# A change to a kernel

A Trainium2 kernel in raw Bass. Each change is traced through the code before it is run; then its result is given, and at the end why.

## The inputs

From the reference program:

~~~python
kernel_name = 'mk_dlrm_tower_d1_rec_r8_602d09'
~~~

The reference program's inputs, by name, type and shape:

~~~text
dense_ctx: float32 [512, 16]
ids: int32 [512, 27]
tbl_0: float32 [125000, 128]
tbl_1: float32 [1000, 128]
tbl_2: float32 [12500, 128]
tbl_3: float32 [12500, 128]
tbl_4: float32 [1250, 128]
tbl_5: float32 [12500, 128]
tbl_6: float32 [12500, 128]
tbl_7: float32 [12500, 128]
tbl_8: float32 [1250, 128]
tbl_9: float32 [12500, 128]
tbl_10: float32 [12500, 128]
tbl_11: float32 [12500, 128]
tbl_12: float32 [1000, 128]
tbl_13: float32 [1000, 128]
tbl_14: float32 [1250, 128]
tbl_15: float32 [1000, 128]
tbl_16: float32 [12500, 128]
tbl_17: float32 [1000, 128]
tbl_18: float32 [1250, 128]
tbl_19: float32 [1000, 128]
tbl_20: float32 [1000, 128]
tbl_21: float32 [1000, 128]
tbl_22: float32 [1000, 128]
tbl_23: float32 [1000, 128]
tbl_24: float32 [1000, 128]
tbl_25: float32 [1000, 128]
tbl_26: float32 [1000, 128]
W_top1: float32 [367, 512]
b_top1: float32 [512]
W_top2: float32 [512, 256]
b_top2: float32 [256]
W_top3: float32 [256, 1]
~~~

## The kernel

This version passes the check below.

~~~python
from contextlib import ExitStack
import numpy as np
import concourse.bass as bass
from concourse import mybir
P = 128
T = 4
B = T * P
F = 27
RING = F - 1
HALF = RING // 2
COLS = HALF + 1
DENSE = 16
H1, H2 = 512, 256
N1, N2 = H1 // P, H2 // P
KT = 4
LAST_K = 96
HOT = 11
CH = 8
PAIR = 2
ONEHOTS = 5
RAWS = 3
SPLITS = 4
PER = 4
GB = 8
SLOTS = 32
WARM = 4
V = [125000, 1000, 12500, 12500, 1250, 12500, 12500, 12500, 1250, 12500, 12500, 12500, 1000,
     1000, 1250, 1000, 12500, 1000, 1250, 1000, 1000, 1000, 1000, 1000, 1000, 1000, 1000]
ROWS = 1000
HOT_F = [f for f in range(F) if V[f] == ROWS][:HOT]
GAT_F = [f for f in range(F) if f not in HOT_F]
ORDER = GAT_F + HOT_F
NG = len(GAT_F)
GG = [list(range(a, min(a + PER, NG))) for a in range(0, NG, PER)]
PAIRS = [list(range(a, min(a + PAIR, HOT))) for a in range(0, HOT, PAIR)]
F32 = mybir.dt.float32
F32R = mybir.dt.float32r
I32 = mybir.dt.int32
I16 = mybir.dt.int16
U32 = mybir.dt.uint32
ALU = mybir.AluOpType
ACT = mybir.ActivationFunctionType
STEPS = """
    hot 0 0, hot 0 1, turn 0 0, hot 1 0, hot 1 1, turn 0 1, hot 2 0, turn 0 2, hot 2 1, turn 0 3,
    hot 3 0, turn 1 0, hot 3 1, turn 1 1, hot 4 0, hot 4 1, turn 1 2, hot 5 0, hot 5 1,
    dots 0 0, dots 0 1, turn 1 3, l1 0, dots 1 0, dots 1 1, l2 0, l3 0, turn 2 0, l1 1, turn 2 1, l2 1, l3 1,
    turn 2 2, turn 2 3, dots 2 0, dots 2 1, turn 3 0, l1 2, turn 3 1, l2 2, l3 2, turn 3 2, turn 3 3,
    dots 3 0, dots 3 1, l1 3, l2 3, l3 3"""
STEPS = [(x.split()[0], *map(int, x.split()[1:])) for x in STEPS.split(",")]
TURNS = [x[1:] for x in STEPS if x[0] == "turn"]
def build(nc, ids, ids_hot, hot_rows, tables, dense, w1, w2, wb, consts, take_c, out):
    with ExitStack() as ctx:
        def sb(name, shape, dt=F32):
            return ctx.enter_context(nc.sbuf_tensor(name, shape, dt))
        def sem(name):
            return ctx.enter_context(nc.semaphore(name))
        ids_sb = sb("ids_sb", [P, T * F], I32)
        csb = sb("csb", [P, P + CH])
        mask = sb("mask", [P, HALF], I32)
        warm = sb("warm", [P, 512])
        idsb = sb("idsb", [P, HOT, B], I16)
        raw = sb("raw", [P, RAWS, CH * P])
        hi = sb("hi", [P, SPLITS, CH * P], F32R)
        lo = sb("lo", [P, SPLITS, CH * P], F32R)
        onehot = sb("onehot", [P, ONEHOTS, PAIR * B], F32R)
        E = sb("E", [P, T, NG, P])
        eT = sb("eT", [P, B, SLOTS])
        G = sb("G", [P, KT, B])
        w1_sb = sb("w1_sb", [P, KT, H1])
        w2_sb = sb("w2_sb", [P, N1, H2])
        wb_sb = sb("wb_sb", [P, 2 * N2])
        h1 = sb("h1", [P, 2, H1])
        h2 = sb("h2", [P, 2, H2])
        y = sb("y", [P, T])
        ident = csb[:, 0:P]
        ps = ctx.enter_context(nc.psum_tensor("ps", [P, 8, 512], F32))
        TURN, DOTS, L1, L2 = 2, 4, 0, 1
        ids_in, const_in, dense_in, w_in = sem("ids_in"), sem("const_in"), sem("dense_in"), sem("w_in")
        idsb_in = [sem(f"idsb_in{b}") for b in range(len(PAIRS))]
        raw_in = [sem(f"raw_in{k}") for k in range(HOT)]
        gathered = {(t, g): sem(f"gathered{t}_{g}") for t in range(T) for g in range(len(GG))}
        warm_set, G_zero, pad_set = sem("warm_set"), sem("G_zero"), sem("pad_set")
        hi_done, lo_done = sem("hi_done"), sem("lo_done")
        onehot_done, onehot_used = sem("onehot_done"), sem("onehot_used")
        hot_out = sem("hot_out")
        turn_done, turn_out = sem("turn_done"), sem("turn_out")
        dots_done, base_out, dots_out = sem("dots_done"), sem("base_out"), sem("dots_out")
        l1_done, l1_out = sem("l1_done"), sem("l1_out")
        l2_done, l2_out = sem("l2_done"), sem("l2_out")
        l3_done, l3_out, stored = sem("l3_done"), sem("l3_out"), sem("stored")
        block = ctx.enter_context(nc.Block())
        def hot_bank(b, j):
            return 4 * (b % 2) + j
        def dots_bank(t, w):
            return DOTS + 2 * w
        def spread(t, w, s, first, n):
            b0 = dots_bank(t, w)
            src = ps[32 * s:32 * s + F, b0:b0 + 2, 0:GB * 2 * F].rearrange("p b (g r j) -> p r j b g", r=2, j=F)
            return src[:, s % 2, first:first + 4 * (n - 1) + 1:4, :, :]
        def place(t, w, s, m, n):
            c0 = t * P + 32 * s + 2 * GB * w
            return G[32 * m:32 * m + F, 0:n, c0:c0 + 2 * GB].rearrange("p k (b g) -> p k b g", b=2)
        @block.sync
        def _(sp):
            sp.dma_start(ids_sb[:, :], ids).then_inc(ids_in, 16)
            sp.dma_start(raw[:, 0, :], hot_rows[:, 0, :]).then_inc(raw_in[0], 16)
            sp.dma_start(idsb[:, 0:PAIR, :], ids_hot[:, 0:PAIR, :].to_broadcast([P, PAIR, B])).then_inc(idsb_in[0], 16)
            sp.dma_start(raw[:, 1, :], hot_rows[:, 1, :]).then_inc(raw_in[1], 16)
            for b in range(1, len(PAIRS)):
                k0, k1 = PAIRS[b][0], PAIRS[b][-1] + 1
                sp.dma_start(idsb[:, k0:k1, :],
                             ids_hot[:, k0:k1, :].to_broadcast([P, k1 - k0, B])).then_inc(idsb_in[b], 16)
                for k in PAIRS[b]:
                    if k >= RAWS:
                        sp.wait_ge(lo_done, k - RAWS + 1)
                    sp.dma_start(raw[:, k % RAWS, :], hot_rows[:, k, :]).then_inc(raw_in[k], 16)
                if b == 2:
                    sp.wait_ge(G_zero, 1)
                    sp.dma_start(G[64:64 + DENSE + 1, KT - 1, :], dense).then_inc(dense_in, 16)
                    sp.dma_start(w1_sb[:, :, :], w1).then_inc(w_in, 16)
                    sp.dma_start(w2_sb[:, :, :], w2.rearrange("(k p) n -> p k n", p=P)).then_inc(w_in, 16)
                    sp.dma_start(wb_sb[:, :], wb).then_inc(w_in, 16)
                    sp.dma_start(mask[:, :], take_c).then_inc(w_in, 16)
            sp.wait_ge(l3_out, T)
            sp.dma_start(out.rearrange("(p t) f -> p (t f)", t=T), y[:, :]).then_inc(stored, 16)
            sp.wait_ge(stored, 16)
        @block.gpsimd
        def _(pool):
            pool.memset(warm[:, :], 0.0).then_inc(warm_set, 1)
            pool.wait_ge(ids_in, 16)
            for t in range(T):
                for g, slots in enumerate(GG):
                    for slot in slots:
                        f = ORDER[slot]
                        pool.indirect_dma_start(
                            out=E[:, t, slot, :], out_offset=None, in_=tables[f],
                            in_offset=bass.IndirectOffsetOnAxis(
                                ap=ids_sb[:, t * F + f:t * F + f + 1].bitcast(U32), axis=0),
                        ).then_inc(gathered[t, g], 16)
        @block.tensor
        def _(pe):
            def hot(b, half):
                if half == 0 and b >= 2:
                    pe.wait_ge(hot_out, PAIR * (b - 1))
                for c in range(half * CH // 2, (half + 1) * CH // 2):
                    u = CH * b + c
                    pe.wait_ge(onehot_done, u + 1)
                    for j, k in enumerate(PAIRS[b]):
                        if c == 0:
                            pe.wait_ge(lo_done, k + 1)
                        rows = slice(c * P, (c + 1) * P)
                        cols = onehot[:, u % ONEHOTS, j * B:(j + 1) * B]
                        acc = ps[:, hot_bank(b, j), :]
                        pe.matmul(acc, hi[:, k % SPLITS, rows], cols, start=(c == 0), stop=False)
                        mm = pe.matmul(acc, lo[:, k % SPLITS, rows], cols, start=False, stop=(c == CH - 1))
                    mm.then_inc(onehot_used, 1)
            def turn(t, g):
                i = TURNS.index((t, g))
                pe.wait_ge(gathered[t, g], 16 * len(GG[g]))
                if i >= 2:
                    pe.wait_ge(turn_out, i - 1)
                for q, slot in enumerate(GG[g]):
                    mm = pe.transpose(ps[:, TURN + i % 2, q * P:(q + 1) * P], E[:, t, slot, :], ident)
                mm.then_inc(turn_done, 1)
            def dots(t, w):
                if w == 0:
                    pe.wait_ge(turn_out, TURNS.index((t, len(GG) - 1)) + 1)
                    if t == 0:
                        pe.wait_ge(hot_out, HOT)
                        pe.wait_ge(pad_set, 1)
                if t:
                    pe.wait_ge(dots_out, 4 * (2 * (t - 1) + w + 1))
                for g in range(2 * GB):
                    at = (g % GB) * 2 * F
                    for h in range(2):
                        c = t * P + 64 * h + 2 * (2 * GB * w + g)
                        mm = pe.matmul(ps[64 * h:64 * h + 64, dots_bank(t, w) + g // GB, at:at + 2 * F],
                                       eT[:, c:c + 2, :].rearrange("p s f -> p (s f)"), eT[:, c:c + 2, 0:F], start=True, stop=True)
                mm.then_inc(dots_done, 1)
            def layer1(t):
                if t == 0:
                    pe.wait_ge(w_in, 64)
                    pe.wait_ge(dense_in, 16)
                else:
                    pe.wait_ge(l1_out, t)
                pe.wait_ge(dots_out, 8 * (t + 1))
                for n in range(N1):
                    for k in range(KT):
                        rows = LAST_K if k == KT - 1 else P
                        mm = pe.matmul(ps[:, L1, n * P:(n + 1) * P], w1_sb[0:rows, k, n * P:(n + 1) * P],
                                       G[0:rows, k, t * P:(t + 1) * P], start=(n == 0 and k == 0),
                                       stop=(k == KT - 1), skip_group_check=True)
                mm.then_inc(l1_done, 1)
            def layer2(t):
                if t:
                    pe.wait_ge(l3_out, t)
                pe.wait_ge(l1_out, t + 1)
                for n in range(N2):
                    for k in range(N1):
                        mm = pe.matmul(ps[:, L2, n * P:(n + 1) * P], w2_sb[:, k, n * P:(n + 1) * P],
                                       h1[:, t % 2, k * P:(k + 1) * P], start=(n == 0 and k == 0),
                                       stop=(k == N1 - 1), skip_group_check=True)
                mm.then_inc(l2_done, 1)
            def layer3(t):
                pe.wait_ge(l2_out, t + 1)
                for k in range(N2):
                    mm = pe.matmul(ps[:, L2, H2:H2 + 1], h2[:, t % 2, k * P:(k + 1) * P],
                                   wb_sb[:, N2 + k:N2 + k + 1], start=(k == 0), stop=(k == N2 - 1))
                mm.then_inc(l3_done, 1)
            pe.wait_ge(warm_set, 1)
            for _ in range(WARM):
                pe.matmul(ps[:, 7, :], warm[:, 0:P], warm[:, :], start=True, stop=True)
            pe.wait_ge(const_in, 16)
            for kind, *x in STEPS:
                if kind == "hot":
                    hot(*x)
                elif kind == "turn":
                    turn(*x)
                elif kind == "dots":
                    dots(*x)
                elif kind == "l1":
                    layer1(*x)
                elif kind == "l2":
                    layer2(*x)
                else:
                    layer3(*x)
        @block.vector
        def _(dve):
            def low(k):
                dve.wait_ge(hi_done, k + 1)
                dve.tensor_tensor(lo[:, k % SPLITS, :], raw[:, k % RAWS, :],
                                  hi[:, k % SPLITS, :].bitcast(F32), ALU.subtract).then_inc(lo_done, 1)
            def columns(b, c):
                u, n = CH * b + c, len(PAIRS[b]) * B
                if c == 0:
                    dve.wait_ge(idsb_in[b], 16)
                if u >= ONEHOTS:
                    dve.wait_ge(onehot_used, u - ONEHOTS + 1)
                k0 = PAIRS[b][0]
                dve.tensor_scalar(onehot[:, u % ONEHOTS, 0:n],
                                  idsb[:, k0:k0 + len(PAIRS[b]), :].rearrange("p k s -> p (k s)"),
                                  csb[:, P + c:P + c + 1], None, ALU.is_equal).then_inc(onehot_done, 1)
            dve.memset(eT[:, :, F:], 0.0).then_inc(pad_set, 1)
            dve.wait_ge(const_in, 16)
            for b in range(len(PAIRS)):
                for c in range(CH):
                    columns(b, c)
                    if b == 0 and c < len(PAIRS[0]):
                        low(PAIRS[0][c])
                    if b == 0 and c == 3:
                        dve.memset(G[:, :, :], 0.0).then_inc(G_zero, 1)
                    if b + 1 < len(PAIRS) and c in (4, 6) and (c - 4) // 2 < len(PAIRS[b + 1]):
                        low(PAIRS[b + 1][(c - 4) // 2])
            dve.wait_ge(w_in, 64)
            for t in range(T):
                for w in range(2):
                    for s in range(4):
                        dve.wait_ge(base_out, 4 * (2 * t + w) + s + 1)
                        for m in range(4):
                            n = 4 if m == 0 else 3
                            op = dve.copy_predicated(
                                place(t, w, s, m, n),
                                mask[32 * m:32 * m + F, m:m + 4 * (n - 1) + 1:4].unsqueeze(2).unsqueeze(3)
                                .to_broadcast([F, n, 2, GB]), spread(t, w, s, m, n))
                        op.then_inc(dots_out, 1)
        @block.scalar
        def _(act):
            act.dma_start(csb[:, :], consts).then_inc(const_in, 16)
            def high(k):
                act.wait_ge(raw_in[k], 16)
                if k >= SPLITS:
                    act.wait_ge(onehot_used, CH * ((k - SPLITS) // PAIR + 1))
                act.copy(hi[:, k % SPLITS, :], raw[:, k % RAWS, :]).then_inc(hi_done, 1)
            for k in range(SPLITS):
                high(k)
            for kind, a, b in ((*x, 0, 0)[:3] for x in STEPS):
                if kind == "hot" and b == 1:
                    act.wait_ge(onehot_used, CH * (a + 1))
                    for j, k in enumerate(PAIRS[a]):
                        act.copy(eT[:, :, NG + k], ps[:, hot_bank(a, j), :]).then_inc(hot_out, 1)
                    for k in range(SPLITS + PAIR * a, min(SPLITS + PAIR * (a + 1), HOT)):
                        high(k)
                elif kind == "turn":
                    s0, ns = GG[b][0], len(GG[b])
                    i = TURNS.index((a, b))
                    act.wait_ge(turn_done, i + 1)
                    act.copy(eT[:, a * P:(a + 1) * P, s0:s0 + ns],
                             ps[:, TURN + i % 2, 0:ns * P].rearrange("p (f b) -> p b f", f=ns)).then_inc(turn_out, 1)
                elif kind == "dots":
                    act.wait_ge(dots_done, 2 * a + b + 1)
                    for s in range(4):
                        for m in range(4):
                            n = 4 if m < 2 else 3
                            op = act.copy(place(a, b, s, m, n), spread(a, b, s, HALF + m, n))
                        op.then_inc(base_out, 1)
                elif kind == "l1":
                    act.wait_ge(l1_done, a + 1)
                    act.activation(h1[:, a % 2, :], ps[:, L1, :], ACT.Relu).then_inc(l1_out, 1)
                elif kind == "l2":
                    act.wait_ge(l2_done, a + 1)
                    for n in range(N2):
                        op = act.activation(h2[:, a % 2, n * P:(n + 1) * P], ps[:, L2, n * P:(n + 1) * P],
                                            ACT.Relu, bias=wb_sb[:, n:n + 1])
                    op.then_inc(l2_out, 1)
                elif kind == "l3":
                    act.wait_ge(l3_done, a + 1)
                    act.copy(y[:, a:a + 1], ps[:, L2, H2:H2 + 1]).then_inc(l3_out, 1)
def column_mask():
    mask = np.zeros((4, 32, HALF), np.int32)
    for k in range(HALF):
        mask[:, k + 1:k + HALF + 1, k] = 1
    return mask.reshape(P, HALF)
def first_layer_rows():
    rows = np.full((32, COLS), -1)
    for k in range(HALF):
        for i in range(RING):
            if i != k:
                j = k if k + 1 <= i <= k + HALF else k + HALF
                a, b = sorted((ORDER[i], ORDER[j]))
                rows[i, k] = b * (b - 1) // 2 + a
    for i in range(RING):
        a, b = sorted((ORDER[i], ORDER[RING]))
        rows[i, HALF] = b * (b - 1) // 2 + a
    assert sorted(rows[rows >= 0]) == list(range(F * (F - 1) // 2))
    return rows
def kernel(**inputs):
    import concourse.bacc as bacc
    from concourse.bass_utils import run_bass_kernel_spmd
    W1 = np.asarray(inputs["W_top1"])
    rows = first_layer_rows()
    w1 = np.zeros((4, 32, KT, H1), W1.dtype)
    for k in range(COLS):
        used = rows[:, k] >= 0
        w1[k % 4, used.nonzero()[0], k // 4] = W1[rows[used, k]]
    w1[2, 0:DENSE, KT - 1] = W1[F * (F - 1) // 2:]
    w1[2, DENSE, KT - 1] = np.asarray(inputs["b_top1"])
    ids = np.asarray(inputs["ids"]).reshape(2, 2, P // 4, T, F).transpose(0, 2, 1, 3, 4)
    consts = np.concatenate([np.eye(P), CH * np.arange(P)[:, None] + np.arange(CH)], 1).astype(np.float32)
    hot_rows = np.zeros((HOT, P, CH * P), np.float32)
    for k, f in enumerate(HOT_F):
        hot_rows[k, 0:ROWS // CH] = np.asarray(inputs[f"tbl_{f}"]).reshape(ROWS // CH, CH * P)
    dense = np.ones((DENSE + 1, B), np.float32)
    dense[0:DENSE] = np.asarray(inputs["dense_ctx"]).reshape(P, T, DENSE).transpose(2, 1, 0).reshape(DENSE, B)
    arrays = {
        "ids": ids.reshape(P, T * F),
        "ids_hot": ids.reshape(P, T, F)[:, :, HOT_F].transpose(2, 1, 0).reshape(1, HOT, B).astype(np.int16),
        "hot_rows": hot_rows.transpose(1, 0, 2),
        "dense": dense,
        "w1": w1.reshape(P, KT, H1),
        "w2": inputs["W_top2"],
        "wb": np.concatenate([np.asarray(inputs["b_top2"]).reshape(N2, P).T,
                              np.asarray(inputs["W_top3"]).reshape(N2, P).T], 1),
        "consts": consts,
        "mask": column_mask(),
    }
    for f in GAT_F:
        arrays[f"tbl_{f}"] = inputs[f"tbl_{f}"]
    nc = bacc.Bacc("TRN2", target_bir_lowering=False, num_devices=1)
    aps = {}
    for name in arrays:
        a = arrays[name] = np.ascontiguousarray(arrays[name])
        aps[name] = nc.dram_tensor(f"in_{name}", a.shape, mybir.dt.from_np(a.dtype), kind="ExternalInput").ap()
    out = nc.dram_tensor("out", (B, 1), F32, kind="ExternalOutput").ap()
    build(nc, aps["ids"], aps["ids_hot"], aps["hot_rows"], {f: aps[f"tbl_{f}"] for f in GAT_F}, aps["dense"],
          aps["w1"], aps["w2"], aps["wb"], aps["consts"], aps["mask"], out)
    r = run_bass_kernel_spmd(nc, [{f"in_{n}": a for n, a in arrays.items()}], core_ids=[0])
    return r.results[0]["out"]
~~~

## The check

Each version is built for the chip and then run in the instruction-level simulator with its race detector on. The run must end, and the outputs must be finite and agree with the reference within bounds. A version can fail by a data race, a semaphore race, a deadlock, NaN or inf, wrong values, a read of memory that it has not written, or a refusal by the build. The simulator fills memory that was never written with NaN and refuses most reads of bytes that still belong to an earlier tile.

## Change 1, to the kernel above

~~~diff
--- before.py
+++ after.py
@@ -14,10 +14,10 @@
 N1, N2 = H1 // P, H2 // P
 KT = 4
 LAST_K = 96
-HOT = 11
+HOT = 13
 CH = 8
 PAIR = 2
-ONEHOTS = 5
+ONEHOTS = 6
 RAWS = 3
 SPLITS = 4
 PER = 4
@@ -33,6 +33,14 @@
 NG = len(GAT_F)
 GG = [list(range(a, min(a + PER, NG))) for a in range(0, NG, PER)]
 PAIRS = [list(range(a, min(a + PAIR, HOT))) for a in range(0, HOT, PAIR)]
+IDS = 3
+BY_ACT = [2 if b == len(PAIRS) - 1 else 1 for b in range(len(PAIRS))]
+BY_DVE = [CH - n for n in BY_ACT]
+FIRST = [sum(BY_DVE[:b]) for b in range(len(PAIRS) + 1)]
+GIVES = [[1, 3, n - 1] for n in BY_DVE]
+def gives_until(u):
+    b = max(x for x in range(len(PAIRS)) if FIRST[x] <= u)
+    return sum(map(len, GIVES[:b])) + sum(c < u - FIRST[b] for c in GIVES[b]) + 1
 F32 = mybir.dt.float32
 F32R = mybir.dt.float32r
 I32 = mybir.dt.int32
@@ -41,11 +49,11 @@
 ALU = mybir.AluOpType
 ACT = mybir.ActivationFunctionType
 STEPS = """
-    hot 0 0, hot 0 1, turn 0 0, hot 1 0, hot 1 1, turn 0 1, hot 2 0, turn 0 2, hot 2 1, turn 0 3,
-    hot 3 0, turn 1 0, hot 3 1, turn 1 1, hot 4 0, hot 4 1, turn 1 2, hot 5 0, hot 5 1,
-    dots 0 0, dots 0 1, turn 1 3, l1 0, dots 1 0, dots 1 1, l2 0, l3 0, turn 2 0, l1 1, turn 2 1, l2 1, l3 1,
-    turn 2 2, turn 2 3, dots 2 0, dots 2 1, turn 3 0, l1 2, turn 3 1, l2 2, l3 2, turn 3 2, turn 3 3,
-    dots 3 0, dots 3 1, l1 3, l2 3, l3 3"""
+    hot 0 0, turn 0 0, hot 0 1, turn 0 1, hot 1 0, turn 0 2, turn 0 3, hot 1 1, turn 1 0, hot 2 0, turn 1 1,
+    hot 2 1, turn 1 2, turn 1 3, hot 3 0, turn 2 0, hot 3 1, turn 2 1, hot 4 0, turn 2 2, turn 2 3, hot 4 1,
+    hot 5 0, turn 3 0, turn 3 1, hot 5 1, hot 6 0, turn 3 2, hot 6 1, turn 3 3,
+    dots 0 0, dots 0 1, dots 1 0, dots 1 1, l1 0, dots 2 0, dots 2 1, l2 0, l1 1, dots 3 0, dots 3 1,
+    l3 0, l2 1, l1 2, l3 1, l2 2, l3 2, l1 3, l2 3, l3 3"""
 STEPS = [(x.split()[0], *map(int, x.split()[1:])) for x in STEPS.split(",")]
 TURNS = [x[1:] for x in STEPS if x[0] == "turn"]
 def build(nc, ids, ids_hot, hot_rows, tables, dense, w1, w2, wb, consts, take_c, out):
@@ -55,44 +63,46 @@
         def sem(name):
             return ctx.enter_context(nc.semaphore(name))
         ids_sb = sb("ids_sb", [P, T * F], I32)
-        csb = sb("csb", [P, P + CH])
+        csb = sb("csb", [P, P + 2 * CH])
         mask = sb("mask", [P, HALF], I32)
-        warm = sb("warm", [P, 512])
-        idsb = sb("idsb", [P, HOT, B], I16)
+        idsb = sb("idsb", [P, IDS, PAIR, B], I16)
         raw = sb("raw", [P, RAWS, CH * P])
         hi = sb("hi", [P, SPLITS, CH * P], F32R)
         lo = sb("lo", [P, SPLITS, CH * P], F32R)
         onehot = sb("onehot", [P, ONEHOTS, PAIR * B], F32R)
+        away = sb("away", [P, PAIR * B])
+        onehot_a = sb("onehot_a", [P, 2, PAIR * B], F32R)
         E = sb("E", [P, T, NG, P])
         eT = sb("eT", [P, B, SLOTS])
         G = sb("G", [P, KT, B])
         w1_sb = sb("w1_sb", [P, KT, H1])
         w2_sb = sb("w2_sb", [P, N1, H2])
         wb_sb = sb("wb_sb", [P, 2 * N2])
-        h1 = sb("h1", [P, 2, H1])
-        h2 = sb("h2", [P, 2, H2])
+        h1 = raw[:, 0, :].rearrange("p (t n) -> p t n", t=2)
+        h2 = raw[:, 1, 0:2 * H2].rearrange("p (t n) -> p t n", t=2)
         y = sb("y", [P, T])
         ident = csb[:, 0:P]
         ps = ctx.enter_context(nc.psum_tensor("ps", [P, 8, 512], F32))
-        TURN, DOTS, L1, L2 = 2, 4, 0, 1
+        TURN, L1, L2, DOTS = 2, 0, 1, (4, 6, 2)
         ids_in, const_in, dense_in, w_in = sem("ids_in"), sem("const_in"), sem("dense_in"), sem("w_in")
         idsb_in = [sem(f"idsb_in{b}") for b in range(len(PAIRS))]
         raw_in = [sem(f"raw_in{k}") for k in range(HOT)]
         gathered = {(t, g): sem(f"gathered{t}_{g}") for t in range(T) for g in range(len(GG))}
-        warm_set, G_zero, pad_set = sem("warm_set"), sem("G_zero"), sem("pad_set")
-        hi_done, lo_done = sem("hi_done"), sem("lo_done")
-        onehot_done, onehot_used = sem("onehot_done"), sem("onehot_used")
-        hot_out = sem("hot_out")
+        G_zero, pad_set = sem("G_zero"), sem("pad_set")
+        hi_done, lo_done, ids_out = sem("hi_done"), sem("lo_done"), sem("ids_out")
+        onehot_done, onehot_given = sem("onehot_done"), sem("onehot_given")
+        away_done, onehot_a_done = sem("away_done"), sem("onehot_a_done")
+        pair_done, hot_out = sem("pair_done"), sem("hot_out")
         turn_done, turn_out = sem("turn_done"), sem("turn_out")
         dots_done, base_out, dots_out = sem("dots_done"), sem("base_out"), sem("dots_out")
         l1_done, l1_out = sem("l1_done"), sem("l1_out")
         l2_done, l2_out = sem("l2_done"), sem("l2_out")
         l3_done, l3_out, stored = sem("l3_done"), sem("l3_out"), sem("stored")
         block = ctx.enter_context(nc.Block())
-        def hot_bank(b, j):
-            return 4 * (b % 2) + j
+        def ids_bank(b):
+            return 4 + 2 * (b % 2)
         def dots_bank(t, w):
-            return DOTS + 2 * w
+            return DOTS[(2 * t + w) % 3]
         def spread(t, w, s, first, n):
             b0 = dots_bank(t, w)
             src = ps[32 * s:32 * s + F, b0:b0 + 2, 0:GB * 2 * F].rearrange("p b (g r j) -> p r j b g", r=2, j=F)
@@ -103,13 +113,13 @@
         @block.sync
         def _(sp):
             sp.dma_start(ids_sb[:, :], ids).then_inc(ids_in, 16)
-            sp.dma_start(raw[:, 0, :], hot_rows[:, 0, :]).then_inc(raw_in[0], 16)
-            sp.dma_start(idsb[:, 0:PAIR, :], ids_hot[:, 0:PAIR, :].to_broadcast([P, PAIR, B])).then_inc(idsb_in[0], 16)
-            sp.dma_start(raw[:, 1, :], hot_rows[:, 1, :]).then_inc(raw_in[1], 16)
-            for b in range(1, len(PAIRS)):
-                k0, k1 = PAIRS[b][0], PAIRS[b][-1] + 1
-                sp.dma_start(idsb[:, k0:k1, :],
-                             ids_hot[:, k0:k1, :].to_broadcast([P, k1 - k0, B])).then_inc(idsb_in[b], 16)
+            for b in range(len(PAIRS)):
+                k0, n = PAIRS[b][0], len(PAIRS[b])
+                if b >= IDS:
+                    sp.wait_ge(onehot_a_done, b - IDS + 1)
+                if b:
+                    sp.dma_start(idsb[:, b % IDS, 0:n, :],
+                                 ids_hot[:, k0:k0 + n, :].to_broadcast([P, n, B])).then_inc(idsb_in[b], 16)
                 for k in PAIRS[b]:
                     if k >= RAWS:
                         sp.wait_ge(lo_done, k - RAWS + 1)
@@ -126,7 +136,6 @@
             sp.wait_ge(stored, 16)
         @block.gpsimd
         def _(pool):
-            pool.memset(warm[:, :], 0.0).then_inc(warm_set, 1)
             pool.wait_ge(ids_in, 16)
             for t in range(T):
                 for g, slots in enumerate(GG):
@@ -140,20 +149,29 @@
         @block.tensor
         def _(pe):
             def hot(b, half):
-                if half == 0 and b >= 2:
-                    pe.wait_ge(hot_out, PAIR * (b - 1))
+                if half == 0 and b:
+                    pe.wait_ge(hot_out, PAIR * b)
                 for c in range(half * CH // 2, (half + 1) * CH // 2):
-                    u = CH * b + c
-                    pe.wait_ge(onehot_done, u + 1)
+                    u = FIRST[b] + c
+                    if c < BY_DVE[b]:
+                        pe.wait_ge(onehot_done, u + 1)
+                    elif c == BY_DVE[b]:
+                        pe.wait_ge(onehot_a_done, b + 1)
                     for j, k in enumerate(PAIRS[b]):
                         if c == 0:
                             pe.wait_ge(lo_done, k + 1)
                         rows = slice(c * P, (c + 1) * P)
-                        cols = onehot[:, u % ONEHOTS, j * B:(j + 1) * B]
-                        acc = ps[:, hot_bank(b, j), :]
-                        pe.matmul(acc, hi[:, k % SPLITS, rows], cols, start=(c == 0), stop=False)
-                        mm = pe.matmul(acc, lo[:, k % SPLITS, rows], cols, start=False, stop=(c == CH - 1))
-                    mm.then_inc(onehot_used, 1)
+                        if c < BY_DVE[b]:
+                            cols = onehot[:, u % ONEHOTS, j * B:(j + 1) * B]
+                        else:
+                            a = (c - BY_DVE[b]) * len(PAIRS[b]) + j
+                            cols = onehot_a[:, b % 2, a * B:(a + 1) * B]
+                        pe.matmul(ps[:, j, :], hi[:, k % SPLITS, rows], cols, start=(c == 0), stop=False)
+                        mm = pe.matmul(ps[:, j, :], lo[:, k % SPLITS, rows], cols, start=False, stop=(c == CH - 1))
+                    if c in GIVES[b]:
+                        mm.then_inc(onehot_given, 1)
+                    elif c == CH - 1:
+                        mm.then_inc(pair_done, 1)
             def turn(t, g):
                 i = TURNS.index((t, g))
                 pe.wait_ge(gathered[t, g], 16 * len(GG[g]))
@@ -168,8 +186,11 @@
                     if t == 0:
                         pe.wait_ge(hot_out, HOT)
                         pe.wait_ge(pad_set, 1)
-                if t:
-                    pe.wait_ge(dots_out, 4 * (2 * (t - 1) + w + 1))
+                v = 2 * t + w
+                if v == 2:
+                    pe.wait_ge(turn_out, len(TURNS))
+                if v >= 3:
+                    pe.wait_ge(dots_out, 4 * (v - 2))
                 for g in range(2 * GB):
                     at = (g % GB) * 2 * F
                     for h in range(2):
@@ -207,9 +228,9 @@
                     mm = pe.matmul(ps[:, L2, H2:H2 + 1], h2[:, t % 2, k * P:(k + 1) * P],
                                    wb_sb[:, N2 + k:N2 + k + 1], start=(k == 0), stop=(k == N2 - 1))
                 mm.then_inc(l3_done, 1)
-            pe.wait_ge(warm_set, 1)
+            pe.wait_ge(G_zero, 1)
             for _ in range(WARM):
-                pe.matmul(ps[:, 7, :], warm[:, 0:P], warm[:, :], start=True, stop=True)
+                pe.matmul(ps[:, 3, :], G[:, 0, 0:P], G[:, 0, :], start=True, stop=True)
             pe.wait_ge(const_in, 16)
             for kind, *x in STEPS:
                 if kind == "hot":
@@ -231,26 +252,24 @@
                 dve.tensor_tensor(lo[:, k % SPLITS, :], raw[:, k % RAWS, :],
                                   hi[:, k % SPLITS, :].bitcast(F32), ALU.subtract).then_inc(lo_done, 1)
             def columns(b, c):
-                u, n = CH * b + c, len(PAIRS[b]) * B
+                u, n = FIRST[b] + c, len(PAIRS[b])
                 if c == 0:
-                    dve.wait_ge(idsb_in[b], 16)
+                    dve.wait_ge(ids_out, b + 1)
                 if u >= ONEHOTS:
-                    dve.wait_ge(onehot_used, u - ONEHOTS + 1)
-                k0 = PAIRS[b][0]
-                dve.tensor_scalar(onehot[:, u % ONEHOTS, 0:n],
-                                  idsb[:, k0:k0 + len(PAIRS[b]), :].rearrange("p k s -> p (k s)"),
+                    dve.wait_ge(onehot_given, gives_until(u - ONEHOTS))
+                dve.tensor_scalar(onehot[:, u % ONEHOTS, 0:n * B],
+                                  ps[:, ids_bank(b):ids_bank(b) + n, :].rearrange("p k s -> p (k s)"),
                                   csb[:, P + c:P + c + 1], None, ALU.is_equal).then_inc(onehot_done, 1)
+            dve.memset(G[:, :, :], 0.0).then_inc(G_zero, 1)
             dve.memset(eT[:, :, F:], 0.0).then_inc(pad_set, 1)
             dve.wait_ge(const_in, 16)
             for b in range(len(PAIRS)):
-                for c in range(CH):
+                for c in range(BY_DVE[b]):
                     columns(b, c)
                     if b == 0 and c < len(PAIRS[0]):
                         low(PAIRS[0][c])
-                    if b == 0 and c == 3:
-                        dve.memset(G[:, :, :], 0.0).then_inc(G_zero, 1)
-                    if b + 1 < len(PAIRS) and c in (4, 6) and (c - 4) // 2 < len(PAIRS[b + 1]):
-                        low(PAIRS[b + 1][(c - 4) // 2])
+                    if b + 1 < len(PAIRS) and c in (3, 5) and (c - 3) // 2 < len(PAIRS[b + 1]):
+                        low(PAIRS[b + 1][(c - 3) // 2])
             dve.wait_ge(w_in, 64)
             for t in range(T):
                 for w in range(2):
@@ -265,21 +284,52 @@
                         op.then_inc(dots_out, 1)
         @block.scalar
         def _(act):
+            act.dma_start(idsb[:, 0, :, :], ids_hot[:, 0:PAIR, :].to_broadcast([P, PAIR, B])).then_inc(idsb_in[0], 16)
             act.dma_start(csb[:, :], consts).then_inc(const_in, 16)
+            def indices(b):
+                act.wait_ge(idsb_in[b], 16)
+                if b >= 2:
+                    act.wait_ge(onehot_done, FIRST[b - 1])
+                n = len(PAIRS[b])
+                act.copy(ps[:, ids_bank(b):ids_bank(b) + n, :], idsb[:, b % IDS, 0:n, :]).then_inc(ids_out, 1)
             def high(k):
                 act.wait_ge(raw_in[k], 16)
                 if k >= SPLITS:
-                    act.wait_ge(onehot_used, CH * ((k - SPLITS) // PAIR + 1))
+                    act.wait_ge(pair_done, (k - SPLITS) // PAIR + 1)
                 act.copy(hi[:, k % SPLITS, :], raw[:, k % RAWS, :]).then_inc(hi_done, 1)
-            for k in range(SPLITS):
-                high(k)
+            def columns(b):
+                n = len(PAIRS[b])
+                if b == 0:
+                    act.wait_ge(const_in, 16)
+                if b >= 2:
+                    act.wait_ge(pair_done, b - 1)
+                for x in range(BY_ACT[b]):
+                    c = BY_DVE[b] + x
+                    part = slice(x * n * B, (x + 1) * n * B)
+                    act.activation(away[:, part], idsb[:, b % IDS, 0:n, :].rearrange("p k s -> p (k s)"), ACT.Abs,
+                                   bias=csb[:, P + CH + c:P + CH + c + 1]).then_inc(away_done, 1)
+                used = BY_ACT[b] * n * B
+                act.wait_ge(away_done, sum(BY_ACT[:b + 1]))
+                act.activation(onehot_a[:, b % 2, 0:used], away[:, 0:used], ACT.Relu, bias=1.0,
+                               scale=-1.0).then_inc(onehot_a_done, 1)
+            indices(0)
+            high(0)
+            high(1)
+            indices(1)
+            columns(0)
+            high(2)
+            high(3)
             for kind, a, b in ((*x, 0, 0)[:3] for x in STEPS):
                 if kind == "hot" and b == 1:
-                    act.wait_ge(onehot_used, CH * (a + 1))
+                    if a + 2 < len(PAIRS):
+                        indices(a + 2)
+                    act.wait_ge(pair_done, a + 1)
                     for j, k in enumerate(PAIRS[a]):
-                        act.copy(eT[:, :, NG + k], ps[:, hot_bank(a, j), :]).then_inc(hot_out, 1)
+                        act.copy(eT[:, :, NG + k], ps[:, j, :]).then_inc(hot_out, 1)
                     for k in range(SPLITS + PAIR * a, min(SPLITS + PAIR * (a + 1), HOT)):
                         high(k)
+                    if a + 1 < len(PAIRS):
+                        columns(a + 1)
                 elif kind == "turn":
                     s0, ns = GG[b][0], len(GG[b])
                     i = TURNS.index((a, b))
@@ -335,7 +385,8 @@
     w1[2, 0:DENSE, KT - 1] = W1[F * (F - 1) // 2:]
     w1[2, DENSE, KT - 1] = np.asarray(inputs["b_top1"])
     ids = np.asarray(inputs["ids"]).reshape(2, 2, P // 4, T, F).transpose(0, 2, 1, 3, 4)
-    consts = np.concatenate([np.eye(P), CH * np.arange(P)[:, None] + np.arange(CH)], 1).astype(np.float32)
+    numbers = CH * np.arange(P)[:, None] + np.arange(CH)
+    consts = np.concatenate([np.eye(P), numbers, -numbers], 1).astype(np.float32)
     hot_rows = np.zeros((HOT, P, CH * P), np.float32)
     for k, f in enumerate(HOT_F):
         hot_rows[k, 0:ROWS // CH] = np.asarray(inputs[f"tbl_{f}"]).reshape(ROWS // CH, CH * P)
~~~

### Trace

1. The hunks, in order.
 - Constants: HOT 11→13, ONEHOTS 5→6. New `IDS`, `BY_ACT`, `BY_DVE`, `FIRST`, `GIVES`, `gives_until`.
 - `STEPS` is reordered: all turns now come before the dots.
 - SBUF: `csb` widens, `idsb` becomes a ring of 3, `warm` goes, `away` and `onehot_a` arrive, and `h1`/`h2` alias `raw`.
 - PSUM: hot uses banks 0,1, ids use 4–7, turns 2,3, and dots rotate over (4, 6, 2).
 - Semaphores: `warm_set` and `onehot_used` go. `ids_out`, `onehot_given`, `away_done`, `onehot_a_done` and `pair_done` arrive.
 - Sync: idsb ring waits. Pool: memset gone. PE: new waits, and warm-up reads `G`. DVE: reads ids from PSUM. ACT: `indices`, `columns`. Host: `-numbers` appended.

2. Derived constants. V holds 1000 at 1, 12, 13, 15, 17 and 19–26, which is 13 entries, so HOT=13 is met and NG=14. GG has sizes 4, 4, 4, 2. PAIRS has seven entries, the last `[12]`. BY_DVE = 7×6 then 6, and FIRST = 0,7,14,21,28,35,42,48. GIVES is [1,3,6], last [1,3,5]. `eT` slots 14..26 are hot and 27..31 are pad; all are written.

3. Space, bytes per partition: 432+576+52+6144+12288+16384+16384+24576+4096+8192+28672+65536+8192+8192+4096+16+16 = 203844. The Trainium skill's SBUF page gives about 208 KiB usable, 212992. It fits. Semaphores total about 63 of the 256 on the core, of which some are reserved.

4. Onehot ring. Can DVE overwrite a slot PE still reads? u=6 waits `gives_until(0)`=1, incremented at pair 0, c=1. u=8 gives u'=2, value 2, incremented at c=3. u=20 gives u'=14, value 6+0+1=7, at pair 2, c=1. u=47 gives u'=41, pair 5 c=6: 15+2+1=18, its third give. Each give is at or after the matmul that reads slot u', and every pair ends its DVE part in a give. Closed.

5. Ids in PSUM. `indices(b)` overwrites the bank of pair b-2 after `onehot_done >= FIRST[b-1]`: b=2 needs 7, all of pair 0; b=6 needs 35, pairs 0–4. DVE reads after `ids_out >= b+1`. While DVE reads banks 4,5, ACT writes 6,7, so no bank is shared. PE is on 0–3. ACT writes fp32 there, legal by the PSUM page, and integers up to 999 are exact. Closed.

6. idsb ring. The DMA for b=3 into slot 0 waits `onehot_a_done >= 1`. That Relu follows `away_done`, and `indices(0)` precedes it on ACT's in-order queue, so both readers of slot 0 are finished. b=6 waits 4, the reader of slot 0 for b=3. Pair 0 is loaded from ACT's queue and its `idsb_in[0]` is waited in `indices(0)`. Closed.

7. `away` and `onehot_a`. The Relu reads `away` after `away_done >= sum(BY_ACT[:b+1])`; the last value is 8. Can the next Abs overwrite `away` under the old Relu? `columns(a+1)` comes after `pair_done >= a+1`, and PE reached that only past `onehot_a_done >= a+1`. Ordered. `onehot_a` slot b%2 is rewritten after `pair_done >= b-1`, when pair b-2 is finished. For pair 6, two 512-column parts fill 1024 and PE indexes a=0,1. Values: relu(1-|id-number|) is 1 on equality and 0 otherwise; the bias column is `P + CH + c`, holding -number. `bias=1.0` is an immediate bias; the ScalarE page allows one. The remaining uncertainty is the builder's handling of that constant.

8. hi, lo, raw. `high(4)` waits `pair_done >= 1`, `high(12)` waits 5: the four-slot ring is free. `low(4)` follows `hi_done >= 5`, so it inherits that order. The raw DMA for k waits `lo_done >= k-2`. Closed.

9. Deadlock, first trips. ACT runs indices 0, high 0,1, indices 1, columns 0, high 2,3. high 3 needs raw_in[3], hence lo_done 1, from DVE after `columns(0,0)` and needing only hi 0. DVE low 2 at c=3 needs high 2, which waits on nothing of DVE's beyond that. DVE u=6 needs PE at c=1, available once `G_zero`, const_in and lo 0,1 are in.

10. Deadlock, middle. At `hot 2 1` ACT's `indices(4)` needs onehot_done 21. u=20 needs PE in `hot 2 0`, which needs hot_out 4 from `hot 1 1`. DVE's low 6,7 in pair 2 need high 6,7 from `hot 1 1`, whose raw_in[7] needs lo_done 5, low(4), in pair 1. SP's idsb for b=4 needs onehot_a_done 2, from `hot 0 1`. No cycle.

11. Deadlock, last. low(12) in pair 5 needs high(12), issued at `hot 4 1`. ids_out 7 comes from the first line of `hot 4 1`, needing onehot_done 35. PE and ACT walk the same STEPS, and turn i waits only `turn_out >= i-1`. All 16 turns are listed. Closed.

12. Hot banks. `hot(b,0)` waits `hot_out >= 2b`, so both banks are evacuated. The last copy brings 13. Dots t=0 waits 13, which also implies every DVE read of ids in banks 4–7, through PE's wait for onehot_done 48.

13. Dots rotation. v=0,1,2,3 use banks 4, 6, 2, 4. v=2 overwrites the turn banks after turn_out 16. v=3 waits dots_out 4, v=0 consumed by DVE, itself after ACT's base_out. v=7 waits 20, v=4 consumed. ACT and DVE in one bank pair stay on quadrants s+1 and s; the PSUM page says different quadrants do not collide. DVE is not waiting on anything later than base_out. `l1 1` waits 16, with dots 2 already queued ahead to PE and ACT.

14. Tail reuse. `h1` in raw slot 0 is first written after l1_done 1, after low(12) and high(12) (hot_out 13). `h2` in slot 1 follows k=10. ACT's write of h1 for t=2 follows l1_done 3, and PE ran l2 0 before l1 2; h2 for t=2 follows l3 0 likewise. The L2 bank: l2 1 waits l3_out 1 and is listed after l3 0. L1 waits l1_out t.

15. Warm-up. The removed Pool memset's wait is replaced by `G_zero`. The matmuls read `G[:, 0, :]`, zeros; the dense DMA touches only `G[64:81, 3]`. ACT's writes to that part of `G` come after dots_done. Bank 3 is next written by PE's own turn and starts fresh.

16. Weighing. No fault was found. The riskiest new access is ACT's overwrite of the ids banks under DVE's reads, closed by `act.wait_ge(onehot_done, FIRST[b - 1])`; next is the shared `away`, closed through pair_done. The forecast is a pass.

Verdict before the run: it passes the check (chance of passing: 87 in 100).

### Result

The version passed the check. It also gave the right result on a Trainium2 chip.

## Why change 1 passed

A near version failed with a data race:

~~~text
PsumBankConflict: PSUM bank conflict (core 0): Activation READ(ps) and the earlier DVE READ(ps) both use PSUM bank 4, partitions 0-31, and nothing orders them: the earlier instruction is DVE instruction #5 and engine Activation is only synchronized with DVE instructions through #0.
[cut]
~~~

From that version to this one:

~~~diff
--- before.py
+++ after.py
@@ -117,5 +117,5 @@
                 k0, n = PAIRS[b][0], len(PAIRS[b])
                 if b >= IDS:
-                    sp.wait_ge(ids_out, b - IDS + 1)
+                    sp.wait_ge(onehot_a_done, b - IDS + 1)
                 if b:
                     sp.dma_start(idsb[:, b % IDS, 0:n, :],
@@ -307,6 +307,6 @@
                     c = BY_DVE[b] + x
                     part = slice(x * n * B, (x + 1) * n * B)
-                    act.activation(away[:, part], ps[:, ids_bank(b):ids_bank(b) + n, :].rearrange("p k s -> p (k s)"),
-                                   ACT.Abs, bias=csb[:, P + CH + c:P + CH + c + 1]).then_inc(away_done, 1)
+                    act.activation(away[:, part], idsb[:, b % IDS, 0:n, :].rearrange("p k s -> p (k s)"), ACT.Abs,
+                                   bias=csb[:, P + CH + c:P + CH + c + 1]).then_inc(away_done, 1)
                 used = BY_ACT[b] * n * B
                 act.wait_ge(away_done, sum(BY_ACT[:b + 1]))
~~~

The place that could most easily have broken is the source of ACT's `Abs`. While DVE compares `ps[:, ids_bank(b):ids_bank(b) + n, :]` for pair b, ACT's `columns(b)` needs the same ids, and no wait orders the two reads.

The passing code reads `idsb[:, b % IDS, 0:n, :]`, in SBUF, so in that phase ACT only writes ids banks. There `act.wait_ge(onehot_done, FIRST[b - 1])` puts the overwrite after DVE's reads of pair b-2.

The near version read `ps[:, ids_bank(b):ids_bank(b) + n, :]` in the `Abs`. Its message names an Activation READ and a DVE READ of bank 4, partitions 0-31, with Activation synchronized only through DVE instruction #0. `ids_bank(0)` is 4, so the pair is likely the `Abs` of `columns(0)` and a `tensor_scalar` of pair 0.

The deciding rule stands in the PSUM page and agrees with the message: ScalarE and VectorE may not access one bank and quadrant at once, read against read included.

Moving the source makes the `Abs` a later reader of the `idsb` slot. `sp.wait_ge(onehot_a_done, b - IDS + 1)` therefore replaces the wait on `ids_out`. With the new source and the old wait, the refill could overtake the `Abs`; not run.

The trace in hindsight. The forecast was right, though its reasons close the deciding place only partly. Step 6 counted the `Abs` as a reader of the `idsb` slot. Steps 5 and 7 never said that its SBUF source keeps ACT off the bank DVE reads, and step 16 ranked another access first.

Step 11: "turn i waits only `turn_out >= i-1`". It also waits `gathered[t, g]`, which Pool supplies after `ids_in`.

Step 13: "stay on quadrants s+1 and s". `base_out` only puts ACT past s; with DVE at s=0, ACT may be at 1, 2 or 3, still a different quadrant.

Step 7's doubt about the builder and `bias=1.0` was a guess; the pass settles it.

To carry over. When work on one input held in PSUM is split between ScalarE and VectorE, check whether both read the same bank and quadrant with nothing ordering them. If one side reads the SBUF copy instead, check that the refill of that copy waits for this later reader.
